# A change to a kernel

A Trainium2 kernel in raw Bass. Each change is traced through the code before it is run; then its result is given, and at the end why.

## The inputs

From the reference program:

~~~python
kernel_name = 'mk_early_fusion_d1_tok_img256_r4_9ddec7'
~~~

The reference program's inputs, by name, type and shape:

~~~text
x: float32 [8, 3, 64, 64]
txt: float32 [8, 77, 64]
L0_tok_ln1_g: float32 [192]
L0_tok_ln1_b: float32 [192]
L0_tok_W1: float32 [192, 64]
L0_tok_b1: float32 [64]
L0_tok_ln2_g: float32 [64]
L0_tok_ln2_b: float32 [64]
L0_tok_Wp1: float32 [64, 64]
L0_tok_bp1: float32 [64]
L0_tok_lnp_g: float32 [64]
L0_tok_lnp_b: float32 [64]
L0_tok_Wp2: float32 [64, 64]
L0_tok_bp2: float32 [64]
L0_attn_x_mix: float32 [6, 64]
L0_attn_W_r: float32 [64, 64]
L0_attn_W_k: float32 [64, 64]
L0_attn_W_v: float32 [64, 64]
L0_attn_W_o: float32 [64, 64]
L0_attn_A_w: float32 [64, 64]
L0_attn_B_w: float32 [64, 64]
L0_attn_b_w: float32 [64]
L0_attn_A_a: float32 [64, 64]
L0_attn_B_a: float32 [64, 64]
L0_attn_b_a: float32 [64]
L0_attn_A_g: float32 [64, 128]
L0_attn_B_g: float32 [128, 64]
L0_attn_k_k: float32 [64]
L0_attn_k_a: float32 [64]
L0_attn_r_k: float32 [64]
L0_attn_gn_w: float32 [64]
L0_attn_gn_b: float32 [64]
L0_ffn_Wg: float32 [64, 8]
L0_ffn_bg: float32 [8]
L0_ffn_bias: float32 [8]
L0_ffn_W1: float32 [8, 64, 128]
L0_ffn_b1: float32 [8, 128]
L0_ffn_W2: float32 [8, 128, 64]
L0_ffn_b2: float32 [8, 64]
~~~

## The kernel

This version passes the check below. Parts that the changes do not touch are left out, as marked.

~~~python
from contextlib import ExitStack
import numpy as np
import concourse.bass as bass
from concourse import mybir
F32 = mybir.dt.float32
F32R = mybir.dt.float32r
ALU = mybir.AluOpType
ACT = mybir.ActivationFunctionType
AX = mybir.AxisListType
P = 128
D = 64
BATCH = 8
G = 2
J = 4
C = 32
IMG = 64
TXT = 77
# ... lines 18 to 21 left out
NTXT = -(-TXT // C)
NCH = 3 * NIMG + NTXT
NU = 1 + NIMG + NTXT
E = 8
EH = 128
T = 3
GROUPS = NCH // T
Q = T * G
HALF = Q // 2
# ... lines 31 to 52 left out
def constants():
# ... lines 54 to 67 left out
    seq = (i[:, None] // C == np.arange(J)[None, :]).astype(np.float32)
# ... lines 69 to 79 left out
def build(nc, patches, text, consts, pick, rows, cols, tokw, attw, w1, w2, out):
    ctx = ExitStack()
    with ctx:
        def sb(name, shape, dt=F32):
            return ctx.enter_context(nc.sbuf_tensor(name, shape, dt))
# ... lines 85 to 92 left out
        W2 = sb("W2", [P, E * D])
        def const(name):
            return KC[:, CONST[name]]
# ... lines 96 to 104 left out
        Wlora = sb("Wlora", [P, D + P])
# ... lines 106 to 109 left out
        PK = sb("PK", [P, (E + 1) * P], F32R)
# ... lines 111 to 124 left out
        XT = sb("XT", [P, NU, G, J, C])
# ... lines 126 to 133 left out
        LW = two("LW", [P, G, D])
# ... lines 135 to 139 left out
        RR = two("RR", [P, G, D])
# ... lines 141 to 143 left out
        MM = SQ
# ... lines 145 to 155 left out
        VB = two("VB", [P, G, J, D])
# ... lines 157 to 159 left out
        EJ = [two(f"EJ{i}_", [P, J]) for i in range(2)]
        BL = two("BL", [P, G, BLK + P])
        UW = [t[:, :, :].rearrange("p g (w d) -> p g w d", w=2) for t in PI]
        UB = [t[:, :, :, :].rearrange("p g w t -> p g (w t)").rearrange("p g (j d) -> p g j d", j=J) for t in LKT]
        DE = [t[:, :, :].rearrange("p g t -> p (g t)").rearrange("p (j d) -> p j d", j=J) for t in YI]
        HO = two("HO", [P, BLK + P])
        ARCH = sb("ARCH", [P, NU, NARC])
        W1raw = ARCH[:, 3, 0:E * EH]
        pickraw = ARCH[0:2 * E, 5, 0:E * P]
        ST = two("ST", [P, J * D])
# ... lines 170 to 175 stand in the diff
        rs2 = sb("rs2", [P, Q, 1])
        ve2 = sb("ve2", [P, Q, 1])
        st3, mv3, rs3, ve3 = (sb(n, [P, Q, w]) for n, w in (("st3", 6), ("mv3", 2), ("rs3", 1), ("ve3", 1)))
# ... lines 179 to 184 left out
        PX = sb("PX", [P, Q, E])
        D2 = sb("D2", [P, Q, E, E])
        RKs = sb("RKs", [P, Q, E])
# ... lines 188 to 194 stand in the diff
        DD, D1 = (xh0[:, :, :].rearrange("p q d -> p (q d)")[:, i * Q * E * E:(i + 1) * Q * E * E].rearrange(
            "p (q e f) -> p q e f", q=Q, e=E) for i in range(2))
        RL = [xT0[:, i, 0:HALF * P] for i in range(2)] + [
            t[:, :, :].rearrange("p w t -> p (w t)")[:, 0:HALF * P] for t in FAB[1]]
        HC = [sb(f"HC{i}", [P, HALF * P])[:, :] for i in range(4)] + [
            t[:, :, :, :].rearrange("p w g d -> p (w g d)") for t in (EX[0], EX[1], HAT[0], HAT[1])]
        YS = sb("YS", [P, HALF * P])
        PS = ctx.enter_context(nc.psum_tensor("PS", [P, 8, 512], F32))
# ... lines 203 to 213 left out
        zeros, hi_ready, lo_ready = sems("zeros hi_ready lo_ready")
        (proj_ready, hid_ready, rk_ready, th_ready, sgt_ready, sg_ready, za_ready, ta_ready, wg_ready,
         tw_ready, w_ready, cum_ready, ex_ready, ss_ready, rn_ready, hat_ready, kp_ready, ft_ready, ftc_ready,
         l_ready, p1t_ready, p1_ready) = sems(
             "proj_ready hid_ready rk_ready th_ready sgt_ready sg_ready za_ready ta_ready wg_ready "
             "tw_ready w_ready cum_ready ex_ready ss_ready rn_ready hat_ready kp_ready ft_ready ftc_ready "
# ... lines 220 to 226 left out
        y_ready, ysb_ready, pp_ready, pu_ready, qq_ready, q_ready = (
            sems(f"{n}0 {n}1") for n in ("y_ready", "ysb_ready", "pp_ready", "pu_ready", "qq_ready", "q_ready"))
        s_ready, ops_ready, sps_ready, oo_ready = sems("s_ready ops_ready sps_ready oo_ready")
        (mv2_ready, rs2_ready, og_ready, ogt_ready, ogtc_ready, att_ready, mv3_ready, rs3_ready, xn_ready,
         x1_ready, rank_ready, xr_ready, xd_ready, x2t_ready, xhl_ready, lg_ready, ls_ready, pex_ready,
         cf_ready, cr_ready, cp_ready, ct_ready, ctc_ready) = sems(
             "mv2_ready rs2_ready og_ready ogt_ready ogtc_ready att_ready mv3_ready rs3_ready xn_ready "
             "x1_ready rank_ready xr_ready xd_ready x2t_ready xhl_ready lg_ready ls_ready pex_ready "
             "cf_ready cr_ready cp_ready ct_ready ctc_ready")
        z_ready, c_ready, relu_done, hc_done, y_done, y_sum, ys_ready, fin_ready, fin_done, stored = sems(
            "z_ready c_ready relu_done hc_done y_done y_sum ys_ready fin_ready fin_done stored")
# ... lines 238 to 250 left out
        SLOT = [0, 1, 2, 1, 2, 1] + list(range(NU - NTXT, NU))
        HALVES = (range(0, 2), range(2, 4))
        HQ = [2 * (k % NIMG) for k in range(3 * NIMG)] + [2 * NIMG + 2 * t for t in range(NTXT)]
        def skip(*_):
            pass
        def level(r, li, levels):
            return r * levels + li + 1
        SLOTS = ((4, 0), (1, 2), (3, 5))
        def bank(s, i):
            return PS[:, 3 * s + i, :]
        def wide(r, s):
# ... lines 262 to 267 stand in the diff
            return 2 * r + s + 1 - (2 * r + s + 1 >= DONE[u])
        IMAGE, TEXT = range(4), range(4, 10)
        SCAN_BANK, Z_BANK, C_BANK, Y_BANK, FIN_BANK = 6, (3, 4), (5, 0), 1, 2
        TO, READ = slice(0, BLK), slice(BLK, BLK + P)
        OUT_BANK = (7, 6, 7)
        FFN_BANK = (7, 6, 7)
        def run(patch=skip, words=skip, even=skip, lift=skip, texts=skip, small=skip, mixes=skip, residue=skip,
                clear=skip, factors=skip, blank=skip, remain=skip, image=skip, proj=skip, lora=skip, cum=skip, hats=skip,
                gates=skip, products=skip, keep=skip, turn=skip, apply=skip, lt=skip, tlt=skip, out=skip, fuse=skip,
                step=skip, read=skip, stats=skip, centre=skip, heads=skip, att=skip, split=skip, rest=skip,
                feat=skip, rank=skip, choose=skip, parts=skip, weights=skip, front=skip, back=skip, fold=skip, tail=skip):
# ... lines 279 to 315 left out
            lt(0, 0, 0)
            lora(0, 1)
            tlt(0, 0, 0)
            cum(0, 1)
            lt(0, 1, 0)
            tlt(0, 1, 0)
            hats(0, 1)
            lt(0, 2, 0)
# ... lines 324 to 326 left out
            tlt(0, 2, 0)
# ... lines 328 to 369 left out
            lt(1, 3, 0)
            lt(1, 0, 1)
            apply(1, 1)
            hats(2, 0)
            tlt(1, 3, 0)
            tlt(1, 0, 1)
            lt(1, 1, 1)
            out(1, 0)
            tlt(1, 1, 1)
            lt(1, 2, 1)
            fuse(1, 0)
            tlt(1, 2, 1)
            lt(1, 3, 1)
            gates(2, 0)
            proj(2, 1)
            tlt(1, 3, 1)
# ... lines 386 to 397 left out
            lt(2, 0, 0)
            step(3)
            stats(0)
            tlt(2, 0, 0)
            read(3)
            centre(0)
            lt(2, 1, 0)
            step(4)
            tlt(2, 1, 0)
            hats(2, 1)
            gates(2, 1)
            lt(2, 2, 0)
# ... lines 410 to 412 left out
            tlt(2, 2, 0)
# ... lines 414 to 420 left out
            lt(2, 3, 0)
            lt(2, 0, 1)
            att(0)
            tlt(2, 3, 0)
            tlt(2, 0, 1)
            lt(2, 1, 1)
            tlt(2, 1, 1)
            heads(1)
            split(0)
# ... lines 430 to 440 stand in the diff
            out(2, 1)
            rank(0)
# ... lines 443 to 456 left out
            front(0, 2)
            weights(1, 1)
# ... lines 459 to 466 stand in the diff
            front(1, 1)
            read(7)
# ... lines 469 to 493 stand in the diff
            front(3, 1)
            feat(2, 1)
# ... lines 496 to 530 stand in the diff
            for a, q in enumerate(HALVES):
                sp.dma_start(PT[:, q.start:q.stop, :], patches[:, q.start:q.stop, :]).then_inc(half_patch[a], 16)
            sp.dma_start(KC[:, 0:P], consts[:, 0:P]).then_inc(l_ident, 16)
# ... lines 534 to 536 left out
            sp.dma_start(W2[:, :], w2).then_inc(l_w2, 16)
            width = HALF * D
            for u in range(2 * GROUPS):
                sp.wait_ge(fin_done, u + 1)
                sp.dma_start(out[:, u * width:(u + 1) * width],
                             H1[:, u * HALF:(u + 1) * HALF, :].rearrange("p q d -> p (q d)")).then_inc(stored, 16)
            sp.wait_ge(stored, 16 * 2 * GROUPS)
        @block.gpsimd
        def _(pool):
# ... lines 546 to 561 left out
            def patch(a):
                rsqrt0(HALVES[a], half_var[a], 1, half_rs[a])
            def words():
# ... lines 565 to 573 stand in the diff
            def blank():
                pool.wait_ge(w_rest, 1)
                pool.wait_ge(pick_ready, 1)
                w = ARC["Rf"]
                t = ARCH[:, :, ARC["T"]].rearrange("p u (j g d) -> p u j g d", j=J, g=G)
                for u in range(1, LAST):
                    nc.gpsimd.memset(t[0:D, u, :, 1, :], 0.0)
                c0.link(nc.gpsimd.memset(ARCH[0:D, :, w.start + P:w.stop], 0.0))
                for u in range(1, LAST):
# ... lines 583 to 585 left out
            def remain():
                pool.wait_ge(hi_ready, 1)
                nc.gpsimd.tensor_tensor(PK[0:2 * E, E * P + D:(E + 1) * P], AW[0:2 * E, ATTW["b2"]][:, 0:D],
                                        PK[0:2 * E, E * P:E * P + D].bitcast(F32), ALU.subtract)
# ... lines 590 to 595 left out
            def block(dst, src):
                return nc.gpsimd.tensor_tensor(dst, src.to_broadcast([P, J, D]),
                                               const("block").rearrange("p (j d) -> p j d", j=J), ALU.mult)
# ... lines 599 to 617 left out
            def gates(r, s):
# ... lines 619 to 625 left out
                for g in range(G):
                    last = block(BL[s][:, g, 0:BLK].rearrange("p (j d) -> p j d", j=J),
                                 BP[r % 2][s][:, g:g + 1, :])
                last.then_inc(bpb_ready, 1)
            def fuse(r, s):
                u = SLOTS[r][s]
                if u not in (0, LAST):
                    pool.wait_ge(qq_ready[s], level(r, 3, 4))
                    nc.gpsimd.tensor_tensor(DE[s], const("fold").unsqueeze(1).to_broadcast([P, J, D]),
                                            EJ[r % 2][s][:, :].unsqueeze(2).to_broadcast([P, J, D]), ALU.mult)\
# ... lines 636 to 668 left out
        def _(act):
            copy = nc.scalar.copy
# ... lines 671 to 675 left out
            def texts():
                act.wait_ge(xtr_ready, 1)
                src = PS[:, 0:2, :].rearrange("p b n -> p (b n)").rearrange("p (q j c) -> p q j c", j=J, c=C)
# ... lines 679 to 683 left out
            def factors():
                act.wait_ge(l_pick, 16)
                act.wait_ge(zeros, 1)
                copy(PK[0:2 * E, 0:E * P], pickraw).then_inc(pick_ready, 1)
                act.wait_ge(l_attw, 16)
                copy(PK[0:2 * E, E * P:E * P + D], AW[0:2 * E, ATTW["b2"]][:, 0:D])
                copy(WgH[:, 0:E], AW[:, ATTW["Wg"]]).then_inc(hi_ready, 1)
                act.wait_ge(l_w1, 16)
                copy(W1h[:, :], W1raw).then_inc(w_rounded, 1)
            def image(i, a):
# ... lines 694 to 696 left out
                if i == 5:
                    act.wait_ge(half_tr[a], 4)
                    act.wait_ge(memsets, 1)
                    src = PS[:, 6 + a, 0:2 * P].rearrange("p (q j c) -> p q j c", j=J, c=C)
                    for u in ((0, 2), (1,))[a]:
                        copy(XT[D:P, u, :, :, 1:C], src[D:P, :, :, 0:C - 1])
                    for u in ((1,), (2, 3))[a]:
                        last = copy(XT[D:P, u, :, :, 0:1], src[D:P, :, :, C - 1:C])
                    last.then_inc(half_xa[a], 1)
            def proj(r, s):
# ... lines 707 to 709 left out
                copy(RK[s][:, :, :, :].rearrange("p g w d -> p (g w d)"), bank(s, 0)).then_inc(rk_ready, 1)
                act.wait_ge(hid_ready, 2 * r + (s + 1))
                act.wait_ge(memsets, 1)
                nc.scalar.activation(TH[s][0:D, :], wide(r, s)[0:D, 0:G * P], ACT.Tanh).then_inc(th_ready, 1)
                nc.scalar.activation(SG[s][:, :], wide(r, s)[:, G * P:2 * G * P], ACT.Tanh, scale=0.5)\
                    .then_inc(sgt_ready, 1)
            def lora(r, s):
# ... lines 717 to 719 left out
                nc.scalar.activation(TWd[s][:, :, :], wide(r, s)[:, 0:2 * G * D].rearrange(
                    "p (g w d) -> p g w d", g=G, w=2)[:, :, 0, :], ACT.Tanh, scale=0.5).then_inc(tw_ready, 1)
            def cum(r, s):
                act.wait_ge(cum_ready, 2 * r + (s + 1))
                if r:
                    act.wait_ge(kp_ready, 2 * (r - 1) + (s + 1))
                nc.scalar.activation(EX[s][:, :, :, :].rearrange("p w g d -> p (w g d)"),
                                     bank(s, 0)[:, 0:3 * P], ACT.Exp)
                nc.scalar.activation(EJ[r % 2][s][:, :], bank(s, 0)[:, 3 * P:3 * P + J], ACT.Exp)
                nc.scalar.activation(NN[s][:, :, :].rearrange("p g d -> p (g d)"), bank(s, 0)[:, 0:P],
                                     ACT.Exp, scale=-1.0).then_inc(ex_ready, 1)
            def hats(r, s):
                act.wait_ge(ft_ready, 2 * r + (s + 1))
                copy(FAB[r % 2][s][:, :, :].rearrange("p w t -> p (w t)"), bank(s, 0)).then_inc(ftc_ready, 1)
            def turn(r, s):
                act.wait_ge(p1t_ready, 2 * r + (s + 1))
                copy(PI[s][:, :, :].rearrange("p g t -> p (g t)"), bank(s, 0)[:, 0:G * P]).then_inc(p1_ready, 1)
            def tlt(r, li, s):
                if li < 3:
                    act.wait_ge(pp_ready[s], level(r, li, 3))
                    copy(PI[s][:, :, :].rearrange("p g t -> p (g t)"), bank(s, 2)[:, 0:G * P])\
                        .then_inc(pu_ready[s], 1)
                act.wait_ge(qq_ready[s], level(r, li, 4))
                copy(QT[s][:, :, :].rearrange("p g t -> p (g t)"), bank(s, 1)[:, 0:G * P]).then_inc(q_ready[s], 1)
            def apply(r, s):
                act.wait_ge(lvov_ready, 2 * r + (s + 1))
                copy(ARCH[:, SLOTS[r][s], ARC["OV"].start:ARC["H"].stop], bank(s, 1)[:, P:4 * P])
                copy(LVHA[r % 2][s][:, 0, :, :], pairs(bank(s, 1)[:, 0:P])).then_inc(lv_ready, 1)
            def out(r, s):
                act.wait_ge(uw_ready, 2 * r + (s + 1))
                copy(UW[s].rearrange("p g w d -> p (g w d)"), bank(s, 2)[:, 0:2 * P]).then_inc(uwc_ready, 1)
            def fuse(r, s):
                act.wait_ge(fold_ready, 2 * r + (s + 1))
                if r:
# ... lines 754 to 759 stand in the diff
            def split(i):
                act.wait_ge(xn_ready, i + 1)
# ... lines 762 to 770 stand in the diff
            def parts(i):
                act.wait_ge(cf_ready, i + 1)
# ... lines 773 to 779 stand in the diff
                    x = E * u + e
# ... lines 781 to 795 stand in the diff
        @block.vector
        def _(dve):
            V = nc.vector
            TT, TS, STT = V.tensor_tensor, V.tensor_scalar, V.scalar_tensor_tensor
            c0 = Chain(dve, dve0)
            def variances(src, tiles, done):
                for q in tiles:
                    last = V.bn_stats(st0[:, q, :], src(q))
# ... lines 804 to 807 left out
            def normalised(dst, src, a, count):
                dve.wait_ge(half_var[a], count)
                dve.wait_ge(half_rs[a], count)
                for q in HALVES[a]:
                    last = TS(dst(q), src(q), mv0[:, q, 0:1], rs0[:, q, 0:1], ALU.subtract, ALU.mult)
                return last
            def side_by_side(tiles, centred, ready, scaled, count):
                t, n = slice(tiles.start, tiles.stop), len(tiles)
                dve.wait_ge(ready, count)
                c0.link(TT(centred, HT[:, t, :], mv0[:, t, 0:1].to_broadcast([P, n, D]), ALU.subtract))
                dve.wait_ge(scaled, count)
                return TT(XHD[:, t, :, :], centred.unsqueeze(2).to_broadcast([P, n, 2, D]),
# ... lines 820 to 830 left out
            def texts():
                side_by_side(TEXT, YS[:, :].rearrange("p (q d) -> p q d", q=Q), var_ready, rs_ready, 1)\
# ... lines 833 to 840 left out
            def small():
# ... lines 842 to 846 left out
                TT(gbias[:, :], RW[:, ROWS["bg"]], RW[:, ROWS["bias"]], ALU.add)
                c0.link(TS(lnpH[:, :], CL[:, COLS["lnp_g"].start:COLS["lnp_b"].stop], 0.5, None, ALU.mult))
            def mixes():
# ... lines 850 to 853 left out
                TS(Wlora[:, 0:D], AW[:, ATTW["A_w"]], mix[:, 1:2], None, ALU.mult)
                TS(Wlora[:, D:D + P], AW[:, ATTW["A_g"]], mix[:, 5:6], None, ALU.mult)
                dve.wait_ge(xtr_ready, 1)
                src = PS[:, 0:2, :].rearrange("p b n -> p (b n)").rearrange("p (q j c) -> p q j c", j=J, c=C)
# ... lines 858 to 862 left out
            def image(i, a):
# ... lines 864 to 886 left out
                if i == 5:
                    side_by_side(tiles, n0[:, t, :], half_var[a], half_rs[a], 4).then_inc(half_xh[a], 1)
                    dve.wait_ge(half_tr[a], 4)
                    src = PS[:, 6 + a, 0:2 * P].rearrange("p (q j c) -> p q j c", j=J, c=C)
# ... lines 891 to 897 left out
            def proj(r, s):
                dve.wait_ge(rk_ready, 2 * r + (s + 1))
                TT(ZA[s][:, :, :], RK[s][:, :, 3, :], row("b_a"), ALU.add).then_inc(za_ready, 1)
# ... lines 901 to 904 left out
            def lora(r, s):
                dve.wait_ge(tw_ready, 2 * r + (s + 1))
                TS(LW[s][:, :, :], TWd[s][:, :, :], DECAY / 2, DECAY / 2, ALU.mult, ALU.add).then_inc(w_ready, 1)
            def cum(r, s):
# ... lines 909 to 920 left out
                mm = c1.mark(TT(MM[s][:, :, :], RR[s][:, :, :], K2[s][:, :, :], ALU.mult))
                c1.wait(kn[s])
                b2[s] = c1.mark(STT(B2[s][:, :, :], TA[s][:, :, :], 1.0, KN[s][:, :, :], ALU.add, ALU.mult))
                c1.wait(mm)
                bon[s] = c1.mark(V.tensor_reduce(BON[s][:, :, :], MM[s][:, :, :], AX.X, ALU.add))
            def hats(r, s):
# ... lines 927 to 934 left out
                TT(HAT[s][:, 2, :, :], K2[s][:, :, :], NN[s][:, :, :], ALU.mult).then_inc(hat_ready, 1)
# ... lines 936 to 950 left out
            def products(r, s):
# ... lines 952 to 959 left out
                TT(QT[s][:, :, :], AT[s][:, :, :], twice(const("m1")), ALU.mult).then_inc(q_ready[s], 1)
# ... lines 961 to 969 left out
            def lt(r, li, s):
                dve.wait_ge(y_ready[s], level(r, li, 4))
                TT(YI[s][:, :, :], pairs(bank(s, 2)[:, 0:G * P]), twice(const(f"m{LEVELS[li]}")), ALU.mult)\
                    .then_inc(ysb_ready[s], 1)
            m = Chain(dve, dve2)
            def fuse(r, s):
# ... lines 976 to 984 left out
                if u != LAST:
                    dve.wait_ge(de_ready, len([v for v in DONE if v not in (0, LAST) and DONE[v] <= DONE[u]]))
# ... lines 987 to 994 left out
            def step(k):
# ... lines 996 to 998 left out
                TT(state(k + 1), ARCH[:, u, ARC["H"]], PS[:, SCAN_BANK, TO], ALU.add).then_inc(s_ready, 1)
# ... lines 1000 to 1029 left out
            def att(i):
                dve.wait_ge(att_ready, i + 1)
                for c in range(T):
                    h = HQ[i * T + c]
                    last = TT(H1[:, i * Q + G * c:i * Q + G * (c + 1), :], HT[:, h:h + G, :],
# ... lines 1035 to 1037 left out
            def split(i):
# ... lines 1039 to 1041 left out
                m.link(TT(XN[:, :, :], H1[:, i * Q:(i + 1) * Q, :], mv3[:, :, 0:1].to_broadcast([P, Q, D]),
                          ALU.subtract))
                dve.wait_ge(rs3_ready, i + 1)
                TT(XN[:, :, :], XN[:, :, :], rs3[:, :, :].to_broadcast([P, Q, D]), ALU.mult).then_inc(xn_ready, 1)
            def rest(i):
                dve.wait_ge(xn_ready, i + 1)
                dve.wait_ge(xr_ready, i + 1)
                TT(XD[:, :, 1, :], XN[:, :, :], XD[:, :, 0, :].bitcast(F32), ALU.subtract).then_inc(xd_ready, 1)
            def per_tile(ap):
                return ap.to_broadcast([P, Q, E])
            def rank(i):
                dve.wait_ge(lg_ready, i + 1)
                halves = PS[:, FFN_BANK[i], 0:Q * 2 * E].rearrange("p (q w e) -> p q w e", q=Q, w=2)
                m.link(TT(LG[:, :, :], halves[:, :, 0, :], per_tile(gbias[:, :].unsqueeze(1)), ALU.add))
                m.link(TT(LG[:, :, :], LG[:, :, :], halves[:, :, 1, :], ALU.add))
                largest = m.mark(V.tensor_reduce(M1[:, :, :], LG[:, :, :], AX.X, ALU.max))
                differences = m.mark(TT(DD[:, :, :, :], LG[:, :, :].unsqueeze(2).to_broadcast([P, Q, E, E]),
                                        LG[:, :, :].unsqueeze(3).to_broadcast([P, Q, E, E]), ALU.subtract))
                m.wait(largest)
                TT(LS[:, :, :], LG[:, :, :], per_tile(M1[:, :, :]), ALU.subtract).then_inc(ls_ready, 1)
# ... lines 1062 to 1064 left out
                m.link(STT(square(D1), square(DD), 0.0, const("tri").unsqueeze(1).to_broadcast([P, Q, E * E]),
# ... lines 1066 to 1068 left out
            def choose(i):
# ... lines 1070 to 1074 left out
                TT(CF[:, i * Q:(i + 1) * Q, :], PM[:, :, :], per_tile(RC[:, :, :]), ALU.mult).then_inc(cf_ready, 1)
            def parts(i):
                dve.wait_ge(cf_ready, i + 1)
                dve.wait_ge(cr_ready, i + 1)
                TT(CP[:, :, 1, :].bitcast(F32R), CF[:, i * Q:(i + 1) * Q, :], CP[:, :, 0, :], ALU.subtract)\
                    .then_inc(cp_ready, 1)
            def gated(x):
                dve.wait_ge(relu_done, x + 1)
# ... lines 1083 to 1089 stand in the diff
                    gated(a - 1)
                gated(a)
            def tail():
                gated(NX - 1)
            def fold(u):
                dve.wait_ge(fin_ready, u + 1)
                h = H1[:, u * HALF:(u + 1) * HALF, :]
                TT(h, h, PS[:, FIN_BANK, 0:HALF * D].rearrange("p (q d) -> p q d", q=HALF), ALU.add)\
                    .then_inc(fin_done, 1)
            run(patch=patch, words=words, even=even, lift=lift, texts=texts, small=small, mixes=mixes, image=image, proj=proj,
                lora=lora, cum=cum, hats=hats, gates=gates, products=products, keep=keep, lt=lt, fuse=fuse, step=step, read=read,
# ... lines 1101 to 1103 left out
        def _(pe):
            mm = nc.tensor.matmul
            def transpose(dst, src):
                return nc.tensor.transpose(dst, src, ident)
# ... lines 1108 to 1115 left out
            def doubled(dst, q):
                return transpose(dst, XHD[:, q, :, :].rearrange("p w d -> p (w d)"))
            def texts():
# ... lines 1119 to 1123 left out
                mm(PS[:, 2, 0:D], AW[0:D, ATTW["A_aT"]], AW[0:D, ATTW["B_a"]], start=True, stop=True)\
                    .then_inc(aab_ready, 1)
            def image(i, a):
                if i == 0:
                    pe.wait_ge(l_tokw, 16)
                    pe.wait_ge(half_nt[a], 1)
                    for g, q in enumerate(HALVES[a]):
                        for h in range(2):
                            last = mm(PS[:, 6 + a, g * D:(g + 1) * D], xT0[0:PH, h, q * P:(q + 1) * P],
                                      TW[0:PH, TOKW["W1"]][:, h * D:(h + 1) * D], start=h == 0, stop=h == 1)
                    last.then_inc(half_mm[a], 1)
                if i in (2, 4):
                    pe.wait_ge(half_nt[a], i // 2 + 1)
                    mm(PS[:, 6 + a, 0:P], nT0[:, a, :], TW[:, TOKW[("Wp1", "Wp2")[i // 2 - 1]]], start=True, stop=True)\
# ... lines 1138 to 1147 left out
            masks = const("masks")
            def tile(t, g):
                return t[:, g * P:(g + 1) * P]
            def proj(r, s):
# ... lines 1152 to 1154 left out
                if SLOTS[r][s] > 2:
                    pe.wait_ge(xt_dve, 1)
                    pe.wait_ge(xt_act, 1)
                if SLOTS[r][s] < 4:
                    for a in range(1 if SLOTS[r][s] == 0 else 2):
# ... lines 1160 to 1163 left out
                    pe.wait_ge(gb_ready, 2 * (r - 1) + (s + 1))
                x = XT[:, SLOTS[r][s], :, :, :].rearrange("p g j c -> p (g j c)")
                for g in range(G):
# ... lines 1167 to 1173 stand in the diff
                pe.wait_ge(th_ready, 2 * r + (s + 1))
                pe.wait_ge(sg_ready, 2 * r + (s + 1))
                for g in range(G):
                    o = wide(r, s)[:, g * 2 * D:(g + 1) * 2 * D]
                    mm(o[:, 0:D], tile(TH[s], g), AW[:, ATTW["B_w"]], start=True, stop=True)
                    last = mm(o[:, D:2 * D], tile(SG[s], g), AW[:, ATTW["B_g"]], start=True, stop=True)
                last.then_inc(wg_ready, 1)
            def cum(r, s):
                pe.wait_ge(l_const, 16)
                pe.wait_ge(w_ready, 2 * r + (s + 1))
# ... lines 1184 to 1193 stand in the diff
                    last = transpose(bank(s, 0)[:, w * P:(w + 1) * P], hat.rearrange("p g d -> p (g d)"))
                last.then_inc(ft_ready, 1)
            def products(r, s):
                pe.wait_ge(ftc_ready, 2 * r + (s + 1))
                if r:
                    pe.wait_ge(q_ready[s], level(r - 1, 4, 5))
# ... lines 1200 to 1203 left out
                for w in range(2):
                    for g in range(G):
                        rows_g = slice(g * D, (g + 1) * D)
                        last = mm(bank(s, 2 - g)[:, 2 * w * P:2 * (w + 1) * P], FAB[r % 2][s][rows_g, 2 + w, :],
# ... lines 1208 to 1210 left out
            def turn(r, s):
                pe.wait_ge(q_ready[s], level(r, 0, 5))
                pe.wait_ge(ftc_ready, 2 * r + (s + 1))
                for g in range(G):
                    last = transpose(bank(s, 0)[:, g * P:(g + 1) * P], QT[s][:, g, :])
                last.then_inc(p1t_ready, 1)
            def apply(r, s):
                pe.wait_ge(vb_ready, 2 * r + (s + 1))
                pe.wait_ge(kp_ready, 2 * r + (s + 1))
                pe.wait_ge(lrb_ready, 2 * r + (s + 1))
                for g in range(G):
                    mm(bank(s, 1)[:, g * D:(g + 1) * D], LKT[s][:, g, 0, :], RK[s][:, g, 2, :],
# ... lines 1223 to 1228 stand in the diff
            def lt(r, li, s):
                if li == 0:
                    pe.wait_ge(p1_ready, 2 * r + (s + 1))
                    pe.wait_ge(lrb_ready, 2 * r + (s + 1))
                else:
                    pe.wait_ge(pu_ready[s], level(r, li - 1, 3))
                for g in range(G):
                    last = mm(bank(s, 2)[:, g * P:(g + 1) * P], AT[s][:, g, :], PI[s][:, g, :],
                              start=True, stop=True)
                last.then_inc(y_ready[s], 1)
            def tlt(r, li, s):
                pe.wait_ge(q_ready[s], level(r, li, 5))
                pe.wait_ge(ysb_ready[s], level(r, li, 4))
                if li == 0:
                    pe.wait_ge(lv_ready, 2 * r + (s + 1))
                if li < 3:
                    for g in range(G):
                        last = mm(bank(s, 2)[:, g * P:(g + 1) * P], QT[s][:, g, :], YI[s][:, g, :],
                                  start=True, stop=True)
                    last.then_inc(pp_ready[s], 1)
                for g in range(G):
                    last = mm(bank(s, 1)[:, g * P:(g + 1) * P], YI[s][:, g, :], QT[s][:, g, :],
                              start=True, stop=True)
# ... lines 1252 to 1258 stand in the diff
                last.then_inc(uw_ready, 1)
            def fuse(r, s):
                u = SLOTS[r][s]
                pe.wait_ge(uwc_ready, 2 * r + (s + 1))
                pe.wait_ge(bpb_ready, 2 * r + (s + 1))
                first = BLK if u == LAST else 0
                if u:
                    for g in range(G):
                        mm(bank(s, 1)[g * D:(g + 1) * D, first:BLK + P], UW[s][:, g, 1, :], BL[s][:, g, first:],
                           start=True, stop=True)
                if u != LAST:
                    pe.wait_ge(ub_ready, without(LAST, r, s))
                    for g in range(G):
                        mm(bank(s, 2)[g * D:(g + 1) * D, P:P + BLK], BP[r % 2][s][:, g, :],
                           UB[s][:, g, :, :].rearrange("p j d -> p (j d)"), start=True, stop=True)
                for g in range(G):
                    last = mm(bank(s, 2)[:, g * D:(g + 1) * D], BL[s][:, g, BLK:], UW[s][:, g, 0, :],
# ... lines 1276 to 1279 left out
            def step(k):
# ... lines 1281 to 1291 left out
                for j in range(J):
                    last = mm(PS[:, SCAN_BANK, j * D:(j + 1) * D], t[:, j * P:(j + 1) * P],
                              state(k)[:, j * D:(j + 1) * D], start=True, stop=True)
                last.then_inc(sps_ready, 1)
            def read(k):
# ... lines 1297 to 1302 left out
                for g in range(G):
                    for j in range(J):
                        last = mm(PS[j * C:(j + 1) * C, SCAN_BANK, BLK + g * D:BLK + (g + 1) * D],
                                  rf[:, g * P + j * C:g * P + (j + 1) * C], state(k)[:, j * D:(j + 1) * D],
# ... lines 1307 to 1318 left out
            def att(i):
                pe.wait_ge(ogtc_ready, i + 1)
                for c in range(T):
                    last = mm(PS[:, OUT_BANK[i], c * P:(c + 1) * P], OGT[:, c, :], AW[:, ATTW["W_o"]],
                              start=True, stop=True)
                last.then_inc(att_ready, 1)
            def feat(i, h):
                if h:
                    pe.wait_ge(xhl_ready, 2 * i + h)
# ... lines 1328 to 1330 left out
                for t in range(HALF):
                    last = transpose(PS[:, FFN_BANK[i], t * P:(t + 1) * P],
                                     XD[:, h * HALF + t, :, :].rearrange("p w d -> p (w d)").bitcast(F32))
                last.then_inc(x2t_ready, 1)
            def rank(i):
                pe.wait_ge(hi_ready, 1)
                pe.wait_ge(lo_ready, 1)
                pe.wait_ge(xhl_ready, 2 * i + 2)
                for q in range(Q):
                    last = mm(PS[:, FFN_BANK[i], q * 2 * E:(q + 1) * 2 * E], XHL[i][:, q, :], WgH[:, :],
                              start=True, stop=True)
                last.then_inc(lg_ready, 1)
            def weights(i, h):
# ... lines 1344 to 1356 stand in the diff
                    pe.wait_ge(hoc_ready, NU)
                    pe.wait_ge(t_ready, NU - 1)
                    pe.wait_ge(w_rounded, 1)
                    pe.wait_ge(w_rest, 1)
                if e == 0:
# ... lines 1362 to 1369 stand in the diff
                u, e = divmod(x, E)
                if x == 0:
                    pe.wait_ge(pick_ready, 1)
                    pe.wait_ge(zeros, 1)
                if e == 0:
# ... lines 1375 to 1381 stand in the diff
                hidden(a)
                if a:
# ... lines 1384 to 1388 left out
            def back(u, p):
                if p == 0:
                    if u == 0:
# ... lines 1392 to 1403 stand in the diff
                if u:
                    pe.wait_ge(fin_done, u)
                for t in range(HALF):
                    last = mm(PS[:, FIN_BANK, t * D:(t + 1) * D], YS[:, t * P:(t + 1) * P], const("fold"),
                              start=True, stop=True)
                last.then_inc(fin_ready, 1)
            run(even=even, texts=texts, image=image, proj=proj, lora=lora, cum=cum, hats=hats, products=products,
                turn=turn, apply=apply, lt=lt, tlt=tlt, out=out, fuse=fuse, step=step, read=read, heads=heads, att=att,
                feat=feat, rank=rank, weights=weights, front=front, back=back, fold=fold, tail=tail)
def kernel(**inputs):
# ... lines 1414 to 1418 left out
    def packed(height, layout, width, **parts):
        t = _np.zeros((height, width), _np.float32)
# ... lines 1421 to 1425 left out
    def diagonal(a):
        t = _np.zeros((2, D, 2, D), _np.float32)
# ... lines 1428 to 1431 left out
    patches = patches.reshape(G, J, NIMG, C, PATCH).transpose(1, 3, 2, 0, 4).reshape(P, NIMG * G, PATCH)
    text = _np.zeros((BATCH, NTXT * C, D), _np.float32)
    text[:, :TXT] = w["txt"]
    text = text.reshape(G, J, NTXT, C, D).transpose(1, 3, 2, 0, 4).reshape(P, NTXT * G, D)
# ... lines 1436 to 1445 left out
    b2 = _np.zeros((2, E, P), _np.float32)
# ... lines 1447 to 1466 left out
~~~

## The check

Each version is built for the chip and then run in the instruction-level simulator with its race detector on. The run must end, and the outputs must be finite and agree with the reference within bounds. A version can fail by a data race, a semaphore race, a deadlock, NaN or inf, wrong values, a read of memory that it has not written, or a refusal by the build. The simulator fills memory that was never written with NaN and refuses most reads of bytes that still belong to an earlier tile.

## Change 1, to the kernel above

~~~diff
--- before.py
+++ after.py
@@ -170,6 +170,7 @@
         OO = sb("OO", [P, NCH * G, D])
         H1 = sb("H1", [P, NCH * G, D])
         XHL = [sb(f"XHL{i}", [P, Q, P], F32R) for i in range(GROUPS)]
+        XD5 = sb("XD5", [P, P + 2 * J * (TXT - (NTXT - 1) * C)], F32R)
         CF = sb("CF", [P, GROUPS * Q, E])
         st2 = sb("st2", [P, Q, 6])
         mv2 = sb("mv2", [P, Q, 2])
@@ -188,7 +189,7 @@
         PM = sb("PM", [P, Q, E])
         SM = sb("SM", [P, Q, 1])
         RC = sb("RC", [P, Q, 1])
-        CP = sb("CP", [P, Q, 2, E])
+        CP = sb("CP", [P, Q, P // E, E])
         CT = two("CT", [P, Q * P], F32R)
         X1, XN = (PT[:, :, :].rearrange("p q d -> p (q d)")[:, i * Q * D:(i + 1) * Q * D].rearrange(
             "p (q d) -> p q d", q=Q) for i in range(2))
@@ -262,6 +263,8 @@
             return PS[:, 6 + s, :] if r else bank(s, 1)
         DONE = {u: 2 * r + s + 1 for r, us in enumerate(SLOTS) for s, u in enumerate(us)}
         LAST = NU - 1
+        FINAL, TAIL = 2 * GROUPS - 1, TXT - (NTXT - 1) * C
+        COUNT = [HALF * P] * FINAL + [P + 2 * J * TAIL]
         NX = E * NU
         STEPS = NCH - 1
         def without(u, r, s):
@@ -430,11 +433,9 @@
             lt(2, 2, 1)
             att(1)
             tlt(2, 2, 1)
-            lt(2, 3, 1)
             out(2, 0)
             rest(0)
             feat(0, 0)
-            tlt(2, 3, 1)
             feat(0, 1)
             split(1)
             rest(1)
@@ -459,8 +460,6 @@
             front(0, 3)
             step(6)
             back(0, 0)
-            back(0, 1)
-            back(0, 2)
             read(6)
             front(1, 0)
             step(7)
@@ -469,25 +468,21 @@
             front(1, 2)
             read(8)
             stats(2)
-            back(0, 3)
+            back(0, 1)
             front(1, 3)
             centre(2)
-            back(1, 0)
             front(2, 0)
             fold(0)
-            back(1, 1)
-            back(1, 2)
+            back(1, 0)
             heads(2)
             front(2, 1)
             att(2)
-            back(1, 3)
+            back(1, 1)
             front(2, 2)
             fold(1)
             front(2, 3)
             back(2, 0)
-            back(2, 1)
             split(2)
-            back(2, 2)
             rest(2)
             front(3, 0)
             feat(2, 0)
@@ -496,35 +491,29 @@
             front(3, 2)
             rank(2)
             choose(2)
-            back(2, 3)
+            back(2, 1)
             front(3, 3)
             parts(2)
             fold(2)
             back(3, 0)
-            back(3, 1)
-            back(3, 2)
             weights(2, 0)
             front(4, 0)
             weights(2, 1)
             front(4, 1)
             front(4, 2)
-            back(3, 3)
+            back(3, 1)
             front(4, 3)
             back(4, 0)
-            back(4, 1)
-            back(4, 2)
             front(5, 0)
             fold(3)
             front(5, 1)
             front(5, 2)
-            back(4, 3)
+            back(4, 1)
             front(5, 3)
             fold(4)
             tail()
             back(5, 0)
             back(5, 1)
-            back(5, 2)
-            back(5, 3)
             fold(5)
         @block.sync
         def _(sp):
@@ -565,9 +554,7 @@
                 rsqrt0(TEXT, var_ready, 1, rs_ready)
             def clear():
                 nc.gpsimd.memset(PK[:, :].bitcast(F32), 0.0)
-                for s in range(2):
-                    last = nc.gpsimd.memset(CT[s][:, :].bitcast(F32), 0.0)
-                last.then_inc(zeros, 1)
+                nc.gpsimd.memset(CP[:, :, 2:, :], 0.0).then_inc(zeros, 1)
             def residue():
                 pool.wait_ge(w_rounded, 1)
                 nc.gpsimd.tensor_tensor(W1l[:, :], W1raw, W1h[:, :].bitcast(F32), ALU.subtract).then_inc(w_rest, 1)
@@ -754,6 +741,12 @@
                     act.wait_ge(hov_ready, 2 * (r - 1) + (s + 1))
                 kept = P if SLOTS[r][s] == LAST else P + BLK
                 copy(HO[s][:, 0:kept], bank(s, 2)[:, 0:kept]).then_inc(hoc_ready, 1)
+            def dense(dst, src, u):
+                if u < FINAL:
+                    return copy(dst, src)
+                copy(dst[:, 0:P], src[:, 0:P])
+                return copy(dst[:, P:COUNT[u]].rearrange("p (q c) -> p q c", c=TAIL),
+                            src[:, P:].rearrange("p (q c) -> p q c", c=C)[:, :, 0:TAIL])
             def heads(i):
                 act.wait_ge(ogt_ready, i + 1)
                 copy(OGT[:, :, :].rearrange("p c t -> p (c t)"), PS[:, OUT_BANK[i], 0:T * P]).then_inc(ogtc_ready, 1)
@@ -762,9 +755,11 @@
                 copy(XD[:, :, 0, :], XN[:, :, :]).then_inc(xr_ready, 1)
             def feat(i, h):
                 act.wait_ge(x2t_ready, 2 * i + h + 1)
-                copy(XHL[i][:, h * HALF:(h + 1) * HALF, :].rearrange("p q t -> p (q t)"),
-                     PS[:, FFN_BANK[i], 0:HALF * P])\
-                    .then_inc(xhl_ready, 1)
+                src = PS[:, FFN_BANK[i], 0:HALF * P]
+                last = copy(XHL[i][:, h * HALF:(h + 1) * HALF, :].rearrange("p q t -> p (q t)"), src)
+                if 2 * i + h == FINAL:
+                    last = dense(XD5[:, :], src, FINAL)
+                last.then_inc(xhl_ready, 1)
             def rank(i):
                 act.wait_ge(ls_ready, i + 1)
                 nc.scalar.activation(PX[:, :, :], LS[:, :, :], ACT.Exp).then_inc(pex_ready, 1)
@@ -773,7 +768,7 @@
                 copy(CP[:, :, 0, :].bitcast(F32R), CF[:, i * Q:(i + 1) * Q, :]).then_inc(cr_ready, 1)
             def weights(i, h):
                 act.wait_ge(ct_ready, 2 * i + h + 1)
-                copy(CT[i % 2][0:2 * E, h * HALF * P:(h + 1) * HALF * P], PS[0:2 * E, FFN_BANK[i], 0:HALF * P])\
+                dense(CT[i % 2][:, h * HALF * P:(h + 1) * HALF * P], PS[:, FFN_BANK[i], 0:HALF * P], 2 * i + h)\
                     .then_inc(ctc_ready, 1)
             def front(u, p):
                 for e in (2 * p, 2 * p + 1):
@@ -781,15 +776,22 @@
                     act.wait_ge(z_ready, x + 1)
                     if x >= len(RL):
                         act.wait_ge(hc_done, x - len(RL) + 1)
-                    nc.scalar.activation(RL[x % len(RL)], PS[:, Z_BANK[x % 2], 0:HALF * P], ACT.Relu,
+                    n = COUNT[u]
+                    nc.scalar.activation(RL[x % len(RL)][:, 0:n], PS[:, Z_BANK[x % 2], 0:n], ACT.Relu,
                                          bias=CL[:, COLS["b1e"]][:, e:e + 1]).then_inc(relu_done, 1)
             def back(u, p):
-                if p < E // 2 - 1:
+                if not p:
                     return
                 act.wait_ge(y_sum, u + 1)
                 if u:
                     act.wait_ge(fin_ready, u)
-                copy(YS[:, :], PS[:, Y_BANK, 0:HALF * P]).then_inc(ys_ready, 1)
+                if u < FINAL:
+                    last = copy(YS[:, :], PS[:, Y_BANK, 0:HALF * P])
+                else:
+                    copy(YS[:, 0:P], PS[:, Y_BANK, 0:P])
+                    last = copy(YS[:, P:].rearrange("p (q c) -> p q c", c=C)[:, :, 0:TAIL],
+                                PS[:, Y_BANK, P:COUNT[u]].rearrange("p (q c) -> p q c", c=TAIL))
+                last.then_inc(ys_ready, 1)
             run(texts=texts, factors=factors, image=image, proj=proj, lora=lora, cum=cum, hats=hats, turn=turn,
                 apply=apply, tlt=tlt, out=out, fuse=fuse, heads=heads, split=split, feat=feat, rank=rank, parts=parts, weights=weights,
                 front=front, back=back)
@@ -1083,7 +1085,8 @@
                 dve.wait_ge(c_ready, x + 1)
                 if x >= E:
                     dve.wait_ge(y_done, x - E + 1)
-                TT(HC[x % E], RL[x % len(RL)], PS[:, C_BANK[x % 2], 0:HALF * P], ALU.mult).then_inc(hc_done, 1)
+                n = COUNT[x // E]
+                TT(HC[x % E][:, 0:n], RL[x % len(RL)][:, 0:n], PS[:, C_BANK[x % 2], 0:n], ALU.mult).then_inc(hc_done, 1)
             def front(u, p):
                 a = E * u + 2 * p
                 if a:
@@ -1167,7 +1170,7 @@
                     last = mm(bank(s, 0)[:, g * 4 * D:(g + 1) * 4 * D], tile(x, g), Wproj[:, :],
                               start=True, stop=True)
                 last.then_inc(proj_ready, 1)
-                mm(wide(r, s)[0:D, 0:G * P], Wlora[:, 0:D], x, start=True, stop=True)
+                mm(wide(r, s)[:, 0:G * P], Wlora[:, 0:P], x, start=True, stop=True)
                 mm(wide(r, s)[:, G * P:2 * G * P], Wlora[:, D:D + P], x, start=True, stop=True)\
                     .then_inc(hid_ready, 1)
             def lora(r, s):
@@ -1184,10 +1187,7 @@
                 lw = LW[s][:, :, :].rearrange("p g d -> p (g d)")
                 for i, m in enumerate((masks[:, P:2 * P], masks[:, 0:P], const("suffix"))):
                     mm(bank(s, 0)[:, i * P:(i + 1) * P], m, lw, start=True, stop=True)
-                for g in range(G):
-                    last = mm(bank(s, 0)[g * D:(g + 1) * D, 3 * P:3 * P + J], LW[s][:, g, :], const("seq"),
-                              start=True, stop=True)
-                last.then_inc(cum_ready, 1)
+                mm(bank(s, 0)[:, 3 * P:3 * P + J], lw, const("seq"), start=True, stop=True).then_inc(cum_ready, 1)
             def hats(r, s):
                 pe.wait_ge(hat_ready, 2 * r + (s + 1))
                 for w, hat in enumerate((LVHA[r % 2][s][:, 1, :, :], *(HAT[s][:, w, :, :] for w in range(3)))):
@@ -1223,6 +1223,7 @@
                        start=True, stop=True)
                     mm(bank(s, 1)[:, P + g * D:P + (g + 1) * D], LKT[s][:, g, 1, :], RK[s][:, g, 2, :],
                        start=True, stop=True)
+                for g in range(G):
                     last = mm(bank(s, 1)[g * D:(g + 1) * D, 2 * P:4 * P], KP[s][:, g, :],
                               VB[s][:, g, :, :].rearrange("p j d -> p (j d)"), start=True, stop=True)
                 last.then_inc(lvov_ready, 1)
@@ -1252,7 +1253,7 @@
                 last.then_inc(qq_ready[s], 1)
             def out(r, s):
                 pe.wait_ge(lv_ready, 2 * r + (s + 1))
-                pe.wait_ge(q_ready[s], level(r, 4, 5))
+                pe.wait_ge(q_ready[s], level(r, 3 if SLOTS[r][s] == LAST else 4, 5))
                 for g in range(G):
                     last = mm(bank(s, 2)[:, g * P:(g + 1) * P], QT[s][:, g, :],
                               LVHA[r % 2][s][:, :, g, :], start=True, stop=True)
@@ -1344,13 +1345,14 @@
                 if h:
                     pe.wait_ge(ctc_ready, 2 * i + h)
                 else:
+                    pe.wait_ge(zeros, 1)
                     pe.wait_ge(cp_ready, i + 1)
                 for t in range(HALF):
-                    last = transpose(PS[0:2 * E, FFN_BANK[i], t * P:(t + 1) * P],
+                    last = transpose(PS[:, FFN_BANK[i], t * P:(t + 1) * P],
                                      CP[:, h * HALF + t, :, :].rearrange("p w e -> p (w e)"))
                 last.then_inc(ct_ready, 1)
             def gates_of(u):
-                return CT[u // 2 % 2][:, u % 2 * HALF * P:(u % 2 + 1) * HALF * P]
+                return CT[u // 2 % 2][:, u % 2 * HALF * P:u % 2 * HALF * P + COUNT[u]]
             def hidden(x):
                 u, e = divmod(x, E)
                 if x == 0:
@@ -1362,8 +1364,8 @@
                     pe.wait_ge(xhl_ready, u + 1)
                 if x >= 2:
                     pe.wait_ge(relu_done, x - 1)
-                xhl = XHL[u // 2][:, u % 2 * HALF:(u % 2 + 1) * HALF, :].rearrange("p q t -> p (q t)")
-                z = PS[:, Z_BANK[x % 2], 0:HALF * P]
+                xhl = XD5[:, :] if u == FINAL else XHL[u // 2][:, u % 2 * HALF:(u % 2 + 1) * HALF, :].rearrange("p q t -> p (q t)")
+                z = PS[:, Z_BANK[x % 2], 0:COUNT[u]]
                 mm(z, W1h[:, e * EH:(e + 1) * EH], xhl, start=True, stop=False)
                 mm(z, W1l[:, e * EH:(e + 1) * EH], xhl, start=False, stop=True).then_inc(z_ready, 1)
             def spread(x):
@@ -1375,7 +1377,7 @@
                     pe.wait_ge(ctc_ready, u + 1)
                 if x >= 2:
                     pe.wait_ge(hc_done, x - 1)
-                mm(PS[:, C_BANK[x % 2], 0:HALF * P], PK[:, e * P:(e + 1) * P], gates_of(u),
+                mm(PS[:, C_BANK[x % 2], 0:COUNT[u]], PK[:, e * P:(e + 1) * P], gates_of(u),
                    start=True, stop=True).then_inc(c_ready, 1)
             def front(u, p):
                 a = E * u + 2 * p
@@ -1392,12 +1394,12 @@
                         pe.wait_ge(l_w2, 16)
                     else:
                         pe.wait_ge(ys_ready, u)
-                for e in (2 * p, 2 * p + 1):
+                for e in range(4 * p, 4 * p + 4):
                     pe.wait_ge(hc_done, E * u + e + 1)
-                    mm(PS[(e % 2) * D:(e % 2 + 1) * D, Y_BANK, 0:HALF * P], W2[:, e * D:(e + 1) * D],
-                       HC[e], start=e < 2, stop=False).then_inc(y_done, 1)
-                if p == E // 2 - 1:
-                    mm(PS[:, Y_BANK, 0:HALF * P], PK[:, E * P:(E + 1) * P], gates_of(u), start=False, stop=True)\
+                    mm(PS[(e % 2) * D:(e % 2 + 1) * D, Y_BANK, 0:COUNT[u]], W2[:, e * D:(e + 1) * D],
+                       HC[e][:, 0:COUNT[u]], start=e < 2, stop=False).then_inc(y_done, 1)
+                if p:
+                    mm(PS[:, Y_BANK, 0:COUNT[u]], PK[:, E * P:(E + 1) * P], gates_of(u), start=False, stop=True)\
                         .then_inc(y_sum, 1)
             def fold(u):
                 pe.wait_ge(ys_ready, u + 1)
~~~

### Trace

1. Hunks in order.
- XD5: new F32R tile, 232 columns. CP: [P,Q,2,E] becomes [P,Q,16,E].
- FINAL=5, TAIL=13, COUNT=[384]*5+[232].
- Run list: `lt(2,3,1)` and `tlt(2,3,1)` go; back has two parts per unit, in new places.
- Pool clear: the CT memset is replaced by one of CP rows 2 and up, still signalling zeros.
- ACT: dense helper; feat also fills XD5; weights copies 128 partitions; relu width n; YS copied in parts for unit 5.
- DVE: gated takes width n.
- PE: proj's first Wlora product has 128 output rows; cum's seq product is one matmul; apply's loop is split; out waits for level 3 on LAST; weights transposes a full 128x128; z, C and Y narrow; back runs four experts per part.

2. Shapes. NTXT=3, and SLOT's six entries plus three make NCH=9, so NIMG=2, NU=6, Q=6, HALF=3. TAIL=77-64=13. Unit 5 holds tiles 3..5 of group 2: chunk 7 g=1, then chunk 8 g=0 and g=1. COUNT[5]=128+2*4*13=232. In dense, `src[:, P:]` has 256 columns = 8x32, keeping 8x13=104, and dst[128:232] is 104. Tile columns are ordered (j c), so c<13 are the real tokens. XD5 width is 232. The shapes agree.

3. Is XD5 written before hidden(40)? feat(2,1) copies the XHL half, then XD5, and only then `last.then_inc(xhl_ready, 1)`, value 6. hidden waits `xhl_ready, u + 1` = 6. ScalarE's queue is strict FIFO per the Trainium skill's PSUM page, so rank's XHL read is covered too. PE's rank writes bank 7 only after xhl_ready 6, hence after both PSUM reads.

4. CP: are all 128 columns written before the transpose? Pool zeroes rows 2..15; ACT writes row 0 and DVE row 1. For h=0 PE waits `zeros, 1` and `cp_ready`; cp follows cr_ready through DVE's wait. The h=1 call is later on PE. Output [128,128] from [128,128] matches. PK's memset precedes CP's on Pool, each core taking its own partitions in order, so zeros still covers PK.

5. CT lost its memset. Rows 16..127 now come from the copy, whose source holds transposed zeros. Units 0..4 copy 384 columns; unit 5 copies 232 at offset 384 of CT[0]. `gates_of(5)` reads 384:616, exactly those. Reuse of CT[0] by weights(2,0): ACT waits ct_ready 5, set by PE transposes issued after back(1,1). Matmuls complete in program order, so units 0 and 1 have finished reading.

6. Can the 128-partition transposes in bank 6 or 7 meet a reader that was safe at partitions 0..15? step and read use every partition of bank 6, and the earlier form already shared quadrant 0 and columns with them. step's and read's inner waits are partly left out, but a reader of all partitions had to be ordered already.

7. Lora: `Wlora[:, 0:P]` is inside 192 columns, with 0:64 and 64:192 both written in mixes. Rows 64..127 of the result are unread before the wg products overwrite them, after th_ready and sg_ready. The neighbouring second product already wrote all quadrants of the same bank behind the same waits, so a foreign access there would already have collided.

8. cum: lw is (g d)=128 columns, seq gives 4. Output row g*64+d equals the earlier per-g result. One increment stays. In apply, every matmul is start=True, stop=True in disjoint columns or partition halves, so clearing bits harms nothing, and lvov_ready stays last.

9. Removed level on slot 5. q_ready[1] after rounds 0 and 1 is 10; round 2 gives products 1 plus tlt li=0,1,2, total 14. out waits level(2,3,5)=10+3+1=14. It is met. Pool's `qq_ready` level(r,3,4) wait skips LAST.
Does out's write to bank(1,2) race ACT's PI copy of tlt(2,2,1)? That copy precedes the QT copy that raises q_ready to 14, FIFO, so it is done. DVE's read there is covered by ysb_ready in tlt(2,2,1). UW overwrites PI on ACT only after uw_ready, and lt(2,2,1) has read PI by then.

10. Is the level needed in value? LEVELS is left out in print, but lt masks by `m{LEVELS[li]}`; four levels after m1 span a 32-token chunk, so li=3 would couple tokens 0..15 with 16..31. Real tokens are 0..12. Later tokens cannot enter earlier outputs in a causal chunk, and LAST passes no state on (`if u != LAST`). Padding rows stay finite.

11. Deadlock by the merged back? DVE front(u,p) runs gated(a-1), gated(a), with gated(x) waiting y_done x-7.
- First: back(0,0) needs hc_done 4, from gated(3) in front(0,2). gated(8) in front(1,0) needs y_done 1, given by back(0,0).
- front(1,2): gated(12) needs y_done 5, from back(0,1), which stands later on PE. Does PE reach it? PE's spread in front(1,2) needs at most hc_done 11, from gated(10). read(8) needs state(8) from step(7), earlier on DVE. back(0,1) needs hc_done 8, from front(1,0). PE proceeds.
- front(2,0): gated(16) needs y_done 9. PE does fold(0) (ys_ready 1; ACT's back(0,1) is earlier), then back(1,0) needing hc_done 12. Fine.
- Middle: front(2,2) gated(20) needs 13, with back(1,1) before it. front(3,2) gated(28) needs 21, while PE first runs rank(2), which waits xhl_ready 6 from ACT feat(2,1), ahead of front(3,2). back(2,1) then needs hc_done 24, from gated(23) in front(3,0). Fine.

12. Last trips. gated(36) needs 29: back(3,1) follows front(4,2) directly and needs hc_done 32, from front(4,0). gated(40) needs 33, from back(4,0). gated(44) needs 37: back(4,1) needs hc_done 40, from gated(39) in front(5,0). tail's gated(47) needs 40. back(5,0) then back(5,1) need 44 and 48. ACT relu(x) waits hc_done x-3; relu(45) needs 42, from gated(41) in front(5,1). No cycle.

13. Y bank and YS: back(u,0) waits ys_ready u before overwriting. e=0 and e=1 start different quadrant pairs; later ones accumulate over the same COUNT columns, and the bias product closes with y_sum. ACT back(u,1) waits y_sum u+1 and fin_ready u; for u=5 fold(4) is earlier. For unit 5, YS's unwritten columns hold unit 4's finite values and reach padding tokens only; the fold product maps each column to its own output row.

14. Operands: HC and RL slices are plain 232-column views; DVE has one PSUM input; ACT and DVE PSUM access is legal. SBUF grows 928+2688=3616 bytes per partition; the total cannot be formed from print.

15. Weighing: no fault found. The riskiest new access is PE out(2,1) writing bank(1,2) after the removed level; it is closed by the q_ready wait at 14 and ACT's FIFO order. What remains is unseen lines and the unformed space total. The forecast is a pass.

Verdict before the run: it passes the check (chance of passing: 88 in 100).

### Result

The version passed the check.

## Why change 1 passed

A near version read memory that it had not written, or went out of bounds:

~~~text
RuntimeError: Attempt to read data for sbuf tensor XHL2 (id: 114) accessed memory that's partially uninitialized
~~~

From that version to this one:

~~~diff
--- before.py
+++ after.py
@@ -171,4 +171,5 @@
         H1 = sb("H1", [P, NCH * G, D])
         XHL = [sb(f"XHL{i}", [P, Q, P], F32R) for i in range(GROUPS)]
+        XD5 = sb("XD5", [P, P + 2 * J * (TXT - (NTXT - 1) * C)], F32R)
         CF = sb("CF", [P, GROUPS * Q, E])
         st2 = sb("st2", [P, Q, 6])
@@ -755,6 +756,9 @@
             def feat(i, h):
                 act.wait_ge(x2t_ready, 2 * i + h + 1)
-                dense(XHL[i][:, h * HALF:(h + 1) * HALF, :].rearrange("p q t -> p (q t)"),
-                      PS[:, FFN_BANK[i], 0:HALF * P], 2 * i + h).then_inc(xhl_ready, 1)
+                src = PS[:, FFN_BANK[i], 0:HALF * P]
+                last = copy(XHL[i][:, h * HALF:(h + 1) * HALF, :].rearrange("p q t -> p (q t)"), src)
+                if 2 * i + h == FINAL:
+                    last = dense(XD5[:, :], src, FINAL)
+                last.then_inc(xhl_ready, 1)
             def rank(i):
                 act.wait_ge(ls_ready, i + 1)
@@ -1361,5 +1365,5 @@
                 if x >= 2:
                     pe.wait_ge(relu_done, x - 1)
-                xhl = XHL[u // 2][:, u % 2 * HALF:(u % 2 + 1) * HALF, :].rearrange("p q t -> p (q t)")[:, 0:COUNT[u]]
+                xhl = XD5[:, :] if u == FINAL else XHL[u // 2][:, u % 2 * HALF:(u % 2 + 1) * HALF, :].rearrange("p q t -> p (q t)")
                 z = PS[:, Z_BANK[x % 2], 0:COUNT[u]]
                 mm(z, W1h[:, e * EH:(e + 1) * EH], xhl, start=True, stop=False)
~~~

The easiest place to break is `XHL[2]`, which has two readers with different needs. The expert product for unit 5 wants only 128 + 2·4·13 = 232 packed columns. PE's `rank(2)` still uses `XHL[i][:, q, :]` for every `q in range(Q)`, 128 columns each.

The near version sent the second half through `dense(XHL[i]...)`. That wrote 232 of the half's 384 columns and left 152 unwritten. Its message names `XHL2` as "partially uninitialized". The message does not name the reader. It is likely `rank(2)`, because that version's `hidden` took only `[:, 0:COUNT[u]]`.

The passing version first makes the full `copy(XHL[i][:, h * HALF:(h + 1) * HALF, :]..., src)`. It then packs the same PSUM source into `XD5` with `dense(XD5[:, :], src, FINAL)`. `hidden` takes `XD5` when `u == FINAL`, so both readers find every byte written and in the layout they expect.

Only the last copy carries `xhl_ready`. The Trainium skill's PSUM page states that ScalarE's queue is strict FIFO, so the value 6 also covers the full copy. Both `rank(2)` and `hidden(40)` wait for it. The rule on unwritten bytes comes from the message and the stated check.

The trace in hindsight. The forecast was right. Step 3 decided it: the full half is copied, then `XD5`, then `xhl_ready` 6. It covered `rank`'s read but did not say that a packed-only copy would starve it.

Recounted: 14 for `q_ready`, 232 columns, 3616 bytes, and the `hc_done` and `y_done` values of steps 11 and 12 all hold.

Step 6 rested on left-out waits of `step` and `read`. Step 10 rested on the left-out `LEVELS`, and step 11 partly on left-out lines of PE's `front`. The pass settles the unformed space total, and in the simulator those orders and the dropped level's values. It settles nothing about the chip, which was not run.

To carry over. When a change packs or shortens a buffer for one consumer, list every other reader of that buffer and check that each still finds all its columns written in the layout it expects.
